# A change to a kernel

A Trainium2 kernel in raw Bass. Each change is traced through the code before it is run; then its result is given, and at the end why.

## The inputs

From the reference program:

~~~python
kernel_name = 'mk_adaln_ffn_d1_seqx_r8_489a11'
~~~

The reference program's inputs, by name, type and shape:

~~~text
x: float32 [8, 128, 256]
cond_2048: float32 [8, 256]
L0_cond_ada_w: float32 [256, 1536]
L0_cond_ada_b: float32 [1536]
L0_cond_qkv_w: float32 [256, 6144]
L0_cond_qkv_b: float32 [6144]
L0_cond_out_w: float32 [2048, 256]
L0_cond_out_b: float32 [256]
L0_cond_ffn_w1: float32 [256, 1024]
L0_cond_ffn_b1: float32 [1024]
L0_cond_ffn_w2: float32 [1024, 256]
L0_cond_ffn_b2: float32 [256]
L0_ffn_W_fc: float32 [1024, 256]
L0_ffn_W_proj: float32 [256, 1024]
~~~

## The kernel

This version passes the check below. Parts that the changes do not touch are left out, as marked.

~~~python
from contextlib import ExitStack
import concourse.bass as bass
from concourse import mybir
F32 = mybir.dt.float32
F32R = mybir.dt.float32r
BF16 = mybir.dt.bfloat16
ALU = mybir.AluOpType
ACT = mybir.ActivationFunctionType
AX = mybir.AxisListType
P = 128
B = 8
D = 256
KD = D // P
H = 16
HG = 4
NG = H // HG
SQ = 4
NQ = B // SQ
TQ = SQ * P
HID = 1024
NC = HID // P
UG = NQ * HG
NU = NG * UG
GROUP = 64
SCALE = float(P) ** -0.5
LN_EPS = 1e-6
RMS_EPS = 2.0 ** -23
CLIP = 172 * 2.0 ** -34
HALF_UP = 257.0 / 512.0
SHIFT1, SCALE1, GATE1, SHIFT2, SCALE2, GATE2 = (KD * n for n in range(6))
# ... lines 31 to 36 left out
BQ, BK, BV, BS, BO, BY = 0, 1, 2, 3, 4, 6
def adaln_block(nc, x, cond, ada_w, ada_b, qkv_w, qkv_b, out_w, out_b, ffn_w1, ffn_b1, ffn_w2, ffn_b2,
                w_fc, w_proj, out):
    ctx = ExitStack()
    with ctx:
        def sb(name, shape, dt=F32):
            return ctx.enter_context(nc.sbuf_tensor(name, shape, dt))
        def sem(name):
            return ctx.enter_context(nc.semaphore(name))
        xt = sb("xt", [P, B, D])
        xr = sb("xr", [P, B, D])
        yT = sb("yT", [P, KD, B * P])
        xfull = sb("xfull", [P, KD, TQ])
        x_hi = sb("x_hi", [P, KD, B * P], F32R)
        x_lo = sb("x_lo", [P, KD, B * P], F32R)
        raw_qk = sb("raw_qk", [P, 2 * KD, HG * P])
        raw_v = sb("raw_v", [P, KD, HG * P])
        raw_o = sb("raw_o", [P, HG, D])
        raw_w2 = sb("raw_w2", [P, NC * D // 2])
        wqk_hi = sb("wqk_hi", [P, 2 * KD, HG * P], F32R)
        wqk_lo = sb("wqk_lo", [P, 2 * KD, HG * P], F32R)
        wv_hi = sb("wv_hi", [P, KD, HG * P], F32R)
        wv_lo = sb("wv_lo", [P, KD, HG * P], F32R)
        wo_hi = sb("wo_hi", [P, HG, D], F32R)
        wo_lo = sb("wo_lo", [P, HG, D], F32R)
        w1_hi = sb("w1_hi", [P, KD * HID], F32R)
        w1_lo = sb("w1_lo", [P, KD * HID], F32R)
        w2_hi = sb("w2_hi", [P, NC * D], F32R)
        w2_lo = sb("w2_lo", [P, NC * D], F32R)
        v_hi = sb("v_hi", [P, B, HG * P], F32R)
        v_lo = sb("v_lo", [P, B, HG * P], F32R)
        q_hi = sb("q_hi", [P, TQ], F32R)
        q_lo = sb("q_lo", [P, TQ], F32R)
        k_hi = sb("k_hi", [P, TQ], F32R)
        k_lo = sb("k_lo", [P, TQ], F32R)
        prob = sb("prob", [P, 2, SQ, P])
        p_split = sb("p_split", [P, SQ, 2, P], F32R)
        o_hi = sb("o_hi", [P, TQ], F32R)
        o_lo = sb("o_lo", [P, TQ], F32R)
# ... lines 76 to 79 left out
        hbuf = sb("hbuf", [P, 2, TQ])
# ... lines 81 to 93 left out
        ident = sb("ident", [P, P])
        ident_bf = sb("ident_bf", [P, P], BF16)
        neg_half = sb("neg_half", [P, SQ])
        stats = sb("stats", [P, 2 * B, 6])
# ... lines 98 to 104 stand in the diff
        rows = t_up[:, :].bitcast(F32)
        crow, arow, brow = rows[0:B, 0:D], rows[0:NA, D:D + P], rows[0:NBIAS - NA, D + P:D + 2 * P]
# ... lines 107 to 116 stand in the diff
        bank += [pv_pair[:, 0:TQ], pv_pair[:, TQ:2 * TQ]]
        bank += [ctx.enter_context(nc.psum_tensor(f"bank{n}", [P, TQ], F32)) for n in range(BY, 8)]
        pv_main, pv_rest = (pv_pair[:, :].rearrange("p (s x t) -> p s x t", s=SQ, x=2)[:, :, n, :] for n in range(2))
        cond_in, arow_in, bias_in, ada1_in, ada2_in = (
            sem(n) for n in ("cond_in", "arow_in", "bias_in", "ada1_in", "ada2_in"))
        x_in = [sem(f"x{n}_in") for n in range(NQ)]
        wqk_in, wv_in, wo_in, tern_in = sem("wqk_in"), sem("wv_in"), sem("wo_in"), sem("tern_in")
        w1_in, w2_in, out_done_dma = sem("w1_in"), sem("w2_in"), sem("out_stored")
        zeroed, ident_set, half_set = sem("zeroed"), sem("ident_set"), sem("half_set")
# ... lines 126 to 129 left out
        mod_a, mod_d, xs_hi, xs_lo = sem("mod_a"), sem("mod_d"), sem("xs_hi"), sem("xs_lo")
        wqk_h, wqk_l, wv_h, wv_l, wo_h, wo_l = (
            sem(n) for n in ("wqk_h", "wqk_l", "wv_h", "wv_l", "wo_h", "wo_l"))
        w1_h, w1_l, w2_h, w2_l = (sem(n) for n in ("w1_h", "w1_l", "w2_h", "w2_l"))
        q_mm, k_mm, s_mm, t_mm, v_mm, pv_mm, out_mm = (
            sem(n) for n in ("q_mm", "k_mm", "s_mm", "t_mm", "v_mm", "pv_mm", "out_mm"))
        q_h, k_h, exp_done, p_h, o_h, v_h = (sem(n) for n in ("q_h", "k_h", "exp_done", "p_h", "o_h", "v_h"))
        o_main = sem("o_main")
        max_done, nb_done, rinv_done, q_l, k_l, p_l, o_l, v_l, y_acc = (
            sem(n) for n in ("max_done", "nb_done", "rinv_done", "q_l", "k_l", "p_l", "o_l", "v_l", "y_acc"))
        norm_done = sem("norm_done")
        t_cast, t_summed, t_scaled, t_thrd, t_cmp, t_q, t_done = (
            sem(n) for n in ("t_cast", "t_summed", "t_scaled", "t_thrd", "t_cmp", "t_q", "t_done"))
        gated, gt_mm, xr_done, xrt_mm, xrT_done = (
            sem(n) for n in ("gated", "gt_mm", "xr_done", "xrt_mm", "xrT_done"))
# ... lines 145 to 153 stand in the diff
        w2_v = ffn_w2.rearrange("(n c p) d -> n p c d", n=2, p=P)
        fc_v = w_fc.rearrange("(g n p) d -> g p n d", g=NG, p=P)
        proj_v = w_proj.rearrange("(m p) (g c) -> g p m c", p=P, g=NG)
        V_AT = {1: (4, 5), 2: (6, 7), 5: (0, 1), 6: (2, 3)}
        W1_AT = {4: (0, 1), 5: (2,), 6: (3,)}
        W2_AT = {2: 0, 3: 1, 6: 2, 7: 3}
# ... lines 160 to 162 left out
        def group_units(G, js, last=False):
            for j in js:
                g, jj = (G, j) if j < UG else (G + 1, j - UG)
                vs = V_AT.get(jj, ())
                if last and jj in (5, 6):
                    vs = ()
# ... lines 169 to 174 stand in the diff
            sp.dma_start(crow, cond).then_inc(cond_in, 16)
            sp.dma_start(arow, ada_b.rearrange("(n p) -> n p", p=P)).then_inc(arow_in, 16)
            sp.dma_start(ada_w1, ada_w[:, 0:2 * D].rearrange("(k p) n -> p k n", p=P)).then_inc(ada1_in, 16)
            sp.dma_start(xt[:, SQ:B, :], x[SQ:B].rearrange("b t d -> t b d")).then_inc(x_in[1], 16)
            for s in range(2):
                sp.dma_start(raw_qk[:, s * KD:(s + 1) * KD, :], qkv_v[0, s]).then_inc(wqk_in, 16)
# ... lines 181 to 215 left out
        def _(pool):
# ... lines 217 to 235 left out
            def w2_lo_part(n):
                s, r = slice(n * TQ, (n + 1) * TQ), slice(n % 2 * TQ, (n % 2 + 1) * TQ)
                lo_part(w2_lo[:, s], raw_w2[:, r], w2_hi[:, s], w2_h, n + 1, w2_l)
            def rstd_of(e):
                s = slice(e * SQ, (e + 1) * SQ)
                pool.wait_ge(mv_done, e + 1)
                nc.gpsimd.tensor_scalar(var_eps[:, s], mv[:, s, 1], LN_EPS, 1.0, ALU.add, ALU.mult).then_inc(ve_done, 1)
                if e == 0:
                    pool.wait_ge(half_set, 1)
                pool.wait_ge(ve_done, e + 1)
                nc.gpsimd.tensor_tensor(rstd[:, s], var_eps[:, s], neg_half[:, :], ALU.pow).then_inc(rstd_done, 1)
            def normalise(i, j):
                pool.wait_ge(rinv_done, i + 1)
                e = prob[:, j % 2, :, :]
                nc.gpsimd.tensor_tensor(e, e, rinv[:, j % 2, :].unsqueeze(2).broadcast_to([P, SQ, P]),
                                        ALU.mult).then_inc(norm_done, 1)
# ... lines 252 to 254 left out
            def ternary_values(G):
                pool.wait_ge(t_q, G + 1)
                dst = t_w[:, G, :] if isinstance(G, int) else t_w[:, bass.ds(G, 1), :].rearrange("p g n -> p (g n)")
                nc.gpsimd.tensor_tensor(dst.rearrange("p (s c) -> p s c", c=GROUP),
                                        t_up[:, :].rearrange("p (s c) -> p s c", c=GROUP),
                                        t_scale[:, :].unsqueeze(2).broadcast_to([P, NS, GROUP]), ALU.mult).then_inc(t_done, 1)
            def unit(G, j, last=False):
                normalise(UG * G + j, j)
                if j == 0:
                    wqk_lo_part(3, HG * G + 4)
                if j == 1:
                    wo_lo_part(0, 2 * G + 1)
# ... lines 267 to 277 stand in the diff
                if j == 5:
                    wqk_lo_part(0, HG * G + HG + 1)
                    wqk_lo_part(1, HG * G + HG + 2)
                if j == 6:
                    wqk_lo_part(2, HG * G + HG + 3)
# ... lines 283 to 291 left out
            with pool.Fori(0, NG - 1) as G:
                for g, j, _, _ in group_units(G, range(2, UG + 2)):
                    unit(g, j)
                    if j == 0:
                        ternary_signs(G)
                    if j == 1:
# ... lines 298 to 318 stand in the diff
                nc.scalar.activation(hi, raw, ACT.Copy).then_inc(hi_sem, 1)
            def wv_hi_part(k, loaded):
# ... lines 321 to 328 left out
            def modulate(e, shift, scale, src):
                quad = e % NQ
                act.wait_ge(xt_done, e + 1)
                act.wait_ge(ada_ready, 1 if e < NQ else 2)
                if e >= 1:
                    act.wait_ge(xs_lo, KD * e)
                for s in range(SQ):
                    b = quad * SQ + s
                    m = nc.scalar.activation(xfull[:, 0, s * P:(s + 1) * P], src[0][:, s * P:(s + 1) * P], ACT.Identity,
                                             bias=ada[:, shift, b:b + 1], scale=ada[:, scale, b:b + 1])
                m.then_inc(mod_a, 1)
                act.wait_ge(mod_a, e + 1)
                hi_part(x_hi[:, 0, cols(quad)], xfull[:, 0, :], xs_hi)
                act.wait_ge(mod_d, e + 1)
                hi_part(x_hi[:, 1, cols(quad)], xfull[:, 1, :], xs_hi)
# ... lines 344 to 357 left out
            def unit(G, j, vs, more, last=False):
# ... lines 359 to 362 left out
                for s in range(SQ):
                    e = nc.scalar.activation(prob[:, j % 2, s, :], bank[BS][:, s * P:(s + 1) * P], ACT.Exp,
                                             bias=nbias[:, j % 2, s:s + 1], scale=SCALE,
                                             accum_out=rowsum[:, j % 2, s:s + 1])
# ... lines 367 to 426 left out
            p_hi_part(NU - 1)
            def copy_xrT(quad):
                act.wait_ge(xrt_mm, quad + 1)
# ... lines 430 to 436 stand in the diff
                n = NC * quad + c
# ... lines 438 to 444 stand in the diff
            def x3_hi(quad):
                for k in range(KD):
                    act.wait_ge(x3_done, KD * quad + k + 1)
# ... lines 448 to 455 stand in the diff
                    x3_hi(0)
# ... lines 457 to 487 stand in the diff
            dve.wait_ge(ident_set, 1)
            nc.vector.tensor_copy(ident_bf[:, :], ident[:, :]).then_inc(ident_set, 1)
            def stats_of(e, src):
                quad = e % NQ
                for s in range(SQ):
                    m = nc.vector.bn_stats(stats[:, e * SQ + s, :], src[:, quad * SQ + s, :])
                m.then_inc(st_done, 1)
                dve.wait_ge(st_done, e + 1)
                for s in range(SQ):
                    m = nc.vector.bn_aggr(mv[:, e * SQ + s, :], stats[:, e * SQ + s, :])
                m.then_inc(mv_done, 1)
            def normalise(e, src):
                quad = e % NQ
                dve.wait_ge(mv_done, e + 1)
                dve.wait_ge(rstd_done, e + 1)
# ... lines 503 to 512 stand in the diff
                quad = e % NQ
                dve.wait_ge(xt_done, e + 1)
                dve.wait_ge(ada_ready, 1 if e < NQ else 2)
                if e:
                    dve.wait_ge(xs_lo, KD * e)
                for s in range(SQ):
                    b = quad * SQ + s
                    m = nc.vector.tensor_scalar(xfull[:, 1, s * P:(s + 1) * P], src[1][:, s * P:(s + 1) * P],
                                                ada[:, scale + 1, b:b + 1], ada[:, shift + 1, b:b + 1], ALU.mult, ALU.add)
                m.then_inc(mod_d, 1)
                dve.wait_ge(mod_d, e + 1)
                split_lo(quad, KD * e)
# ... lines 525 to 529 left out
            def biased_lo(lo, psum, at, hi, ready, count, lo_sem):
                dve.wait_ge(ready, count)
                nc.vector.scalar_tensor_tensor(out=lo[:, :], in0=psum[:, :], scalar=bias[:, bass.ds(at, 1)],
                                               in1=hi[:, :].bitcast(F32), op0=ALU.add, op1=ALU.subtract).then_inc(lo_sem, 1)
            def plain_lo(lo, psum, hi, ready, count, lo_sem):
                dve.wait_ge(ready, count)
                nc.vector.tensor_tensor(lo, psum, hi.bitcast(F32), ALU.subtract).then_inc(lo_sem, 1)
            def v_lo_part(b, count, src=BV):
                plain_lo(v_lo[:, b, :], bank[src][:, :], v_hi[:, b, :], v_h, count, v_l)
            def p_lo_part(i):
                plain_lo(p_split[:, :, 1, :], bank[BV][:, :].rearrange("p (s t) -> p s t", s=SQ), p_split[:, :, 0, :], p_h, i + 1, p_l)
            def o_lo_part(G, j):
                i = UG * G + j
                dve.wait_ge(o_h, i + 1)
                if not isinstance(i, int) or i:
                    dve.wait_ge(o_l, i)
                left, hi, lo = (t.rearrange("p (s t) -> p s t", s=SQ) for t in (pv_left, o_hi[:, :], o_lo[:, :]))
                nc.vector.scalar_tensor_tensor(out=left, in0=pv_main, scalar=bias[:, bass.ds(HG * G + VB + j % HG, 1)],
                                               in1=hi.bitcast(F32), op0=ALU.add, op1=ALU.subtract).then_inc(o_main, 1)
                dve.wait_ge(o_main, i + 1)
                nc.vector.tensor_tensor(lo, pv_rest, left, ALU.add).then_inc(o_l, 1)
            def before(G, j, n):
                return (G, j - n) if j >= n else (G - 1, UG + j - n)
            def accumulate(i, G, quad, last=False):
                dve.wait_ge(out_mm, i + 1)
                dve.wait_ge(y_acc, NQ * G + quad + 1)
# ... lines 556 to 571 left out
            def ternary_scale(G):
# ... lines 573 to 578 left out
                nc.vector.tensor_scalar(t_thr[:, :], t_scale[:, :], HALF_UP, None, ALU.mult).then_inc(t_thrd, 1)
            def ternary_compare(G, sign):
                dve.wait_ge(t_thrd, G + 1)
                w = t_bf[:, :].rearrange("p (s c) -> p s c", c=GROUP)
                dst = (t_up if sign > 0 else t_dn)[:, :].rearrange("p (s c) -> p s c", c=GROUP)
                nc.vector.scalar_tensor_tensor(out=dst, in0=w, scalar=float(sign), in1=t_thr[:, :].unsqueeze(2).broadcast_to([P, NS, GROUP]),
                                               op0=ALU.mult, op1=ALU.is_gt).then_inc(t_cmp, 1)
            def add_residual(quad):
# ... lines 587 to 596 stand in the diff
                dve.wait_ge(s_mm, i + 1)
                nc.vector.tensor_reduce(negmax[:, j % 2, :], bank[BS][:, :].rearrange("p (s t) -> p s t", s=SQ),
                                        axis=AX.X, op=ALU.max, negate=True).then_inc(max_done, 1)
                dve.wait_ge(max_done, i + 1)
                nc.vector.tensor_scalar(nbias[:, j % 2, :], negmax[:, j % 2, :], SCALE, None, ALU.mult).then_inc(nb_done, 1)
                if not isinstance(i, int) or i >= 2:
# ... lines 603 to 615 stand in the diff
                if j == 5:
# ... lines 617 to 624 stand in the diff
                    ternary_compare(G, 1 if j == 4 else -1)
                if vs:
                    v_lo_part(vs[1], v_count(G, j, 1), BQ)
# ... lines 628 to 630 left out
            nc.vector.tensor_copy(condT[:, :, :], bank[7][:, 0:KD * B].rearrange("p (k b) -> p k b", k=KD)).then_inc(small_cp, 1)
# ... lines 632 to 658 left out
            with dve.Fori(0, NG - 1) as G:
                for g, j, vs, more in group_units(G, range(2, UG + 2)):
                    unit(g, j, vs, more)
            for g, j, vs, more in group_units(NG - 1, range(2, UG), last=True):
# ... lines 663 to 669 stand in the diff
            def h_lo_part(quad, c):
                n = NC * quad + c
                plain_lo(v_lo[:, c, :], hbuf[:, n % 2, :], v_hi[:, c, :], h_h, n + 1, h_l)
            def x3_steps(quad):
                def gate(c):
                    def step():
                        if c == 0:
                            dve.wait_ge(f2_mm, quad + 1)
                            dve.wait_ge(xs_lo, KD * (4 + quad))
# ... lines 679 to 683 left out
                def residual(c):
                    def step():
                        dve.wait_ge(f2_gated, KD * quad + c + 1)
                        dve.wait_ge(xrT_done, quad + 1)
                        nc.vector.tensor_tensor(xfull[:, c, :], xfull[:, c, :], yT[:, c, cols(quad)], ALU.add).then_inc(x3_done, 1)
                    return step
                return gate(0), gate(1), residual(0), residual(1)
            for c in range(NC):
                h_lo_part(0, c)
# ... lines 693 to 702 stand in the diff
                if c == 0:
# ... lines 704 to 706 left out
                if c == 2:
                    residual0()
# ... lines 709 to 729 stand in the diff
                for n, (ah, al, bh, bl) in enumerate(terms):
                    nc.tensor.matmul(dst, ah, bh, start=start and n == 0, stop=False)
                    nc.tensor.matmul(dst, ah, bl, start=False, stop=False)
                    m = nc.tensor.matmul(dst, al, bh, start=False, stop=stop and n == len(terms) - 1)
                return m
# ... lines 735 to 772 left out
            def out_product(G, j):
                a, quad = j % HG, j // HG
                pe.wait_ge(o_l, UG * G + j + 1)
                pe.wait_ge(wo_l, 2 * G + 1 + a // 2)
                if a == 0:
                    pe.wait_ge(y_acc, NQ * G + quad + 1)
                for c in range(KD):
                    m = split_mm(bank[BY + c][:, :], [(wo_hi[:, a, c * P:(c + 1) * P], wo_lo[:, a, c * P:(c + 1) * P],
                                                       o_hi[:, :], o_lo[:, :])], start=a == 0, stop=a == HG - 1)
# ... lines 782 to 788 stand in the diff
                scores(i, known and i == 0)
                if not known or i >= 1:
                    transpose_p(i - 1, (j - 1) % 2, None if blocks is None else blocks - 1)
                if more:
                    if blocks is not None:
                        pe.wait_ge(v_l, blocks)
                    qk_products(*((G, j + 1) if j < UG - 1 else (G + 1, 0)))
                if extra:
                    extra()
                VG = G + 1 if j in (5, 6) else G
                if vs:
                    pe.wait_ge(p_l, i)
# ... lines 801 to 808 stand in the diff
            pe.wait_ge(ident_set, 1)
# ... lines 810 to 814 left out
            nc.tensor.transpose(bank[6][:, 0:NA], arow, ident[0:NA, 0:NA]).then_inc(small_t, 1)
            def ada_product(c0, c1, w):
                for c in range(c0, c1):
                    for k in range(KD):
                        m = nc.tensor.matmul(bank[5][:, c * B:(c + 1) * B], w[:, k, (c - c0) * P:(c - c0 + 1) * P],
                                             condT[:, k, :], start=k == 0, stop=k == KD - 1)
# ... lines 821 to 829 stand in the diff
            ada_product(0, GATE1, ada_w1)
# ... lines 831 to 834 left out
            nc.tensor.transpose(bank[4][:, 0:NBIAS - NA], brow, ident[0:NBIAS - NA, 0:NBIAS - NA]).then_inc(small_t, 1)
            pe.wait_ge(xs_lo, KD)
# ... lines 837 to 851 left out
            with pe.Fori(0, NG - 1) as G:
                for g, j, vs, more in group_units(G, range(2, UG + 2)):
                    unit(g, j, vs, more)
            def transpose_y(quad):
# ... lines 856 to 862 stand in the diff
                pe.wait_ge(xr_done, quad + 1)
                for c in range(KD):
# ... lines 865 to 973 stand in the diff
_OUTS = [((8, 128, 256), 'float32')]
# ... lines 975 to 991 left out
~~~

## The check

Each version is built for the chip and then run in the instruction-level simulator with its race detector on. The run must end, and the outputs must be finite and agree with the reference within bounds. A version can fail by a data race, a semaphore race, a deadlock, NaN or inf, wrong values, a read of memory that it has not written, or a refusal by the build. The simulator fills memory that was never written with NaN and refuses most reads of bytes that still belong to an earlier tile.

## Change 1, to the kernel above

~~~diff
--- before.py
+++ after.py
@@ -98,7 +98,7 @@
         mv = sb("mv", [P, 2 * B, 2])
         var_eps = sb("var_eps", [P, 2 * B])
         rstd = sb("rstd", [P, 2 * B])
-        ssq = sb("ssq", [P, B, 2])
+        ones = sb("ones", [P, 2], F32R)
         ms = sb("ms", [P, B])
         rms = sb("rms", [P, B])
         xn = prob[:, :, :, :].rearrange("p a s t -> p (a s t)").rearrange("p (s d) -> p s d", s=SQ)
@@ -107,10 +107,18 @@
         ada_w1 = hbuf[:, :, :]
         ada_w2 = xr[:, :, :].rearrange("p (k a) d -> p k (a d)", k=KD)
         raw_w1 = raw_qk[:, :, :].rearrange("p a b -> p (a b)")
-        relu = raw_qk[:, :, :]
+        xn2 = raw_qk[:, 2:4, :].rearrange("p a b -> p (a b)").rearrange("p (s d) -> p s d", s=SQ)
+        relu = raw_w2[:, :].rearrange("p (n t) -> p n t", n=2)
+        h2 = raw_qk[:, 0:2, :]
+        h2_sum = raw_qk[:, 2:4, :]
+        h2_hi, h2_lo = (q_hi, k_hi), (q_lo, k_lo)
+        w1_chunks, wv_chunks, wo_chunks = (
+            tuple(t.rearrange("p (c t) -> p c t", t=TQ) for t in (hi, lo)) for hi, lo in (
+                (w1_hi[:, :], w1_lo[:, :]),
+                (wv_hi[:, :, :].rearrange("p a b -> p (a b)"), wv_lo[:, :, :].rearrange("p a b -> p (a b)")),
+                (wo_hi[:, :, :].rearrange("p a b -> p (a b)"), wo_lo[:, :, :].rearrange("p a b -> p (a b)"))))
         w1T = wqk_hi[:, :, :].rearrange("p a b -> p (a b)")
         w2T = wqk_lo[:, :, :].rearrange("p a b -> p (a b)")
-        junk = hbuf
         pv_left = hbuf[:, 0, :]
         bank = [ctx.enter_context(nc.psum_tensor(f"bank{n}", [P, TQ], F32)) for n in range(BO)]
         pv_pair = ctx.enter_context(nc.psum_tensor("pv_pair", [P, 2 * TQ], F32))
@@ -145,9 +153,10 @@
         f1_mm, gelu_done, h_h, h_l, f2_mm, f2_gated, x3_done = (
             sem(n) for n in ("f1_mm", "gelu_done", "h_h", "h_l", "f2_mm", "f2_gated", "x3_done"))
         wt_mm, wt_cp = sem("wt_mm"), sem("wt_cp")
-        z_mm, relu_done, sq_done, ssq_done, ht_mm, ht_h, ht_l, y3_mm, fin = (
-            sem(n) for n in ("z_mm", "relu_done", "sq_done", "ssq_done", "ht_mm", "ht_h", "ht_l", "y3_mm", "fin"))
-        ms_done, me_done, rms_done = sem("ms_done"), sem("me_done"), sem("rms_done")
+        relu_done = sem("relu_done")
+        z_mm, r_done, r_h, r_l, sq_done, sq_sum, sum_h, sum_l, sum_mm, y3_mm, fin = (
+            sem(n) for n in ("z_mm", "r_done", "r_h", "r_l", "sq_done", "sq_sum", "sum_h", "sum_l", "sum_mm", "y3_mm", "fin"))
+        ones_set, ms_done, rms_done = sem("ones_set"), sem("ms_done"), sem("rms_done")
         block = ctx.enter_context(nc.Block())
         qkv_v = qkv_w.rearrange("(k p) (s g n) -> g s p k n", p=P, s=3, g=NG)
         out_v = out_w.rearrange("(g a p) d -> g p a d", g=NG, a=HG)
@@ -169,6 +178,12 @@
                 yield g, jj, vs, not (last and jj == UG - 1)
         def cols(quad, s=None):
             return slice(quad * TQ, (quad + 1) * TQ) if s is None else slice((quad * SQ + s) * P, (quad * SQ + s + 1) * P)
+        def hidden(quad, c):
+            if quad == 1:
+                return v_hi[:, c, :], v_lo[:, c, :]
+            if c < 4:
+                return tuple(t[:, c, :] for t in w1_chunks)
+            return tuple(t[:, c % 2, :] for t in (wv_chunks if c < 6 else wo_chunks))
         @block.sync
         def _(sp):
             sp.dma_start(xt[:, 0:SQ, :], x[0:SQ].rearrange("b t d -> t b d")).then_inc(x_in[0], 16)
@@ -267,11 +282,13 @@
                 if j == 2:
                     wo_lo_part(1, 2 * G + 2)
                 if last:
-                    if j in W2_AT:
-                        w2_lo_part(W2_AT[j])
                     if j in (4, 5, 6):
                         for n in W1_AT[j]:
                             w1_lo_part(n)
+                    if j == UG - 2:
+                        rstd_of(2)
+                    if j in W2_AT:
+                        w2_lo_part(W2_AT[j])
                     return
                 if j in (3, 4):
                     wv_lo_part(j - 3, KD * G + KD + j - 2)
@@ -298,21 +315,18 @@
                         ternary_values(G)
             for j in range(2, UG):
                 unit(NG - 1, j, last=True)
-            rstd_of(2)
             ternary_signs(NG - 1)
+            rstd_of(3)
             ternary_values(NG - 1)
-            rstd_of(3)
-            for b in range(B):
-                for n in range(2):
-                    pool.wait_ge(relu_done, 2 * b + n + 1)
-                    r = relu[:, 2 * (b % 2) + n, :]
-                    nc.gpsimd.tensor_tensor(r, r, r, ALU.mult).then_inc(sq_done, 1)
-                pool.wait_ge(ssq_done, 2 * b + 2)
-                nc.gpsimd.tensor_tensor(ms[:, b:b + 1], ssq[:, b, 0:1], ssq[:, b, 1:2], ALU.add).then_inc(ms_done, 1)
-                pool.wait_ge(ms_done, b + 1)
-                nc.gpsimd.tensor_scalar(ms[:, b:b + 1], ms[:, b:b + 1], 1.0 / HID, RMS_EPS, ALU.mult, ALU.add).then_inc(me_done, 1)
-                pool.wait_ge(me_done, b + 1)
-                nc.gpsimd.tensor_tensor(rms[:, b:b + 1], ms[:, b:b + 1], neg_half[:, 0:1], ALU.pow).then_inc(rms_done, 1)
+            for quad in range(NQ):
+                for c in range(1, NC):
+                    pool.wait_ge(sq_done, NC * quad + c + 1)
+                    if c > 1:
+                        pool.wait_ge(sq_sum, (NC - 1) * quad + c - 1)
+                    nc.gpsimd.tensor_tensor(h2_sum[:, quad, :], h2_sum[:, quad, :], h2[:, c % 2, :], ALU.add).then_inc(sq_sum, 1)
+                pool.wait_ge(ms_done, quad + 1)
+                nc.gpsimd.tensor_tensor(rms[:, quad * SQ:(quad + 1) * SQ], ms[:, quad * SQ:(quad + 1) * SQ], neg_half[:, :],
+                                        ALU.pow).then_inc(rms_done, 1)
         @block.scalar
         def _(act):
             def hi_part(hi, raw, hi_sem):
@@ -430,7 +444,6 @@
                 for c in range(KD):
                     m = nc.scalar.activation(yT[:, c, cols(quad)], bank[2 + c][:, :], ACT.Copy)
                 m.then_inc(xrT_done, 1)
-            copy_xrT(0)
             modulate(2, SHIFT2, SCALE2, bank[0:2])
             o_hi_part(NG - 1, UG - 1)
             def ffn1_gelu(quad, c):
@@ -438,7 +451,7 @@
                 act.wait_ge(f1_mm, n + 1)
                 if n >= 2:
                     act.wait_ge(h_l, n - 1)
-                nc.scalar.activation(hbuf[:, n % 2, :], bank[BO + n % 2][:, :], ACT.Gelu,
+                nc.scalar.activation(hbuf[:, n % 2, :], bank[n % 2][:, :], ACT.Gelu,
                                      bias=bias[:, F1B + c:F1B + c + 1]).then_inc(gelu_done, 1)
                 act.wait_ge(gelu_done, n + 1)
                 hi_part(v_hi[:, c, :], hbuf[:, n % 2, :], h_h)
@@ -448,8 +461,12 @@
                     hi_part(x_hi[:, k, cols(quad)], xfull[:, k, :], xs_hi)
             for c in range(NC):
                 ffn1_gelu(0, c)
-            modulate(3, SHIFT2, SCALE2, bank[0:2])
+                if c == 3:
+                    copy_xrT(0)
+            modulate(3, SHIFT2, SCALE2, bank[BO:BO + 2])
             copy_xrT(1)
+            act.wait_ge(half_set, 1)
+            nc.scalar.activation(ones[:, :], neg_half[:, 0:2], ACT.Copy, scale=-2.0).then_inc(ones_set, 1)
             for c in range(NC):
                 ffn1_gelu(1, c)
                 if c == 4:
@@ -457,31 +474,42 @@
             for n in range(4):
                 act.wait_ge(wt_mm, n + 1)
                 dst = (w1T, w2T)[n // 2]
-                hi_part(dst[:, (n % 2) * HID:(n % 2 + 1) * HID], bank[n][:, :].bitcast(BF16), wt_cp)
-            def relu_of(b):
-                for n in range(2):
-                    act.wait_ge(z_mm, 2 * b + n + 1)
-                    if b >= 2:
-                        act.wait_ge(ht_mm, b - 1)
-                        act.wait_ge(ssq_done, 2 * b - 2)
-                    nc.scalar.activation(relu[:, 2 * (b % 2) + n, :], bank[2 * (b % 2) + n][:, :],
-                                         ACT.Relu).then_inc(relu_done, 1)
-            def sum_squares(b):
-                for n in range(2):
-                    act.wait_ge(sq_done, 2 * b + n + 1)
-                    if 2 * b + n >= 1:
-                        act.wait_ge(ssq_done, 2 * b + n)
-                    nc.scalar.activation(junk[:, n, :], relu[:, 2 * (b % 2) + n, :], ACT.Square,
-                                         accum_out=ssq[:, b, n:n + 1]).then_inc(ssq_done, 1)
-            relu_of(0)
+                hi_part(dst[:, (n % 2) * HID:(n % 2 + 1) * HID], bank[2 + n][:, :].bitcast(BF16), wt_cp)
+            def relu_of(quad, c):
+                n = NC * quad + c
+                act.wait_ge(z_mm, n + 1)
+                if n >= 2:
+                    act.wait_ge(r_done, n - 1)
+                nc.scalar.activation(relu[:, n % 2, :], bank[n % 2][:, :], ACT.Relu).then_inc(relu_done, 1)
+            def ternary_hidden(quad, c):
+                n = NC * quad + c
+                act.wait_ge(r_done, n + 1)
+                hi_part(hidden(quad, c)[0], hbuf[:, n % 2, :], r_h)
+                if c:
+                    if c > 2:
+                        act.wait_ge(sq_sum, (NC - 1) * quad + c - 2)
+                    elif quad:
+                        act.wait_ge(sq_sum, (NC - 1) * quad)
+                    dst = h2[:, c % 2, :]
+                else:
+                    dst = h2_sum[:, quad, :]
+                nc.scalar.activation(dst, hbuf[:, n % 2, :], ACT.Square).then_inc(sq_done, 1)
+            def sum_hi(quad):
+                act.wait_ge(sq_sum, (NC - 1) * (quad + 1))
+                hi_part(h2_hi[quad][:, :], h2_sum[:, quad, :], sum_h)
+            relu_of(0, 0)
+            for c in range(NC):
+                if c + 1 < NC:
+                    relu_of(0, c + 1)
+                ternary_hidden(0, c)
             x3_hi(1)
-            for b in range(B):
-                if b + 1 < B:
-                    relu_of(b + 1)
-                sum_squares(b)
-                act.wait_ge(ht_mm, b + 1)
-                for n in range(2):
-                    hi_part(v_hi[:, 2 * (b % 2) + n, :], bank[BO + n][:, :], ht_h)
+            sum_hi(0)
+            relu_of(1, 0)
+            for c in range(NC):
+                if c + 1 < NC:
+                    relu_of(1, c + 1)
+                ternary_hidden(1, c)
+            sum_hi(1)
         @block.vector
         def _(dve):
             nc.vector.memset(yT[:, :, :], 0.0).then_inc(y_acc, 1)
@@ -503,10 +531,11 @@
                 if e:
                     dve.wait_ge(xt_done, e)
                 if e == NQ:
-                    dve.wait_ge(t_mm, NU)
+                    dve.wait_ge(w1_l, 4)
+                xn_e = xn if e < NQ else xn2
                 for s in range(SQ):
                     n = e * SQ + s
-                    m = nc.vector.tensor_scalar(xn[:, s, :], src[:, quad * SQ + s, :], mv[:, n, 0:1], rstd[:, n:n + 1],
+                    m = nc.vector.tensor_scalar(xn_e[:, s, :], src[:, quad * SQ + s, :], mv[:, n, 0:1], rstd[:, n:n + 1],
                                                 ALU.subtract, ALU.mult)
                 m.then_inc(xn_done, 1)
             def modulate(e, shift, scale, src):
@@ -587,10 +616,9 @@
                 dve.wait_ge(gt_mm, quad + 1)
                 for n in range(2):
                     s = slice(quad * SQ + 2 * n, quad * SQ + 2 * n + 2)
-                    m = nc.vector.tensor_tensor(xr[:, s, :].rearrange("p s d -> p (s d)"), bank[n][:, :],
+                    m = nc.vector.tensor_tensor(xr[:, s, :].rearrange("p s d -> p (s d)"), bank[BO + n][:, :],
                                                 xt[:, s, :].rearrange("p s d -> p (s d)"), ALU.add)
                 m.then_inc(xr_done, 1)
-                dve.wait_ge(xr_done, quad + 1)
             def unit(G, j, vs, more, last=False):
                 i = UG * G + j
                 first = isinstance(i, int) and i == 0
@@ -603,13 +631,13 @@
                     o_lo_part(*before(G, j, 2))
                 if not first:
                     p_lo_part(i - 1)
-                if last and j == UG - 1:
-                    add_residual(0)
                 dve.wait_ge(exp_done, i + 1)
                 nc.vector.reciprocal(rinv[:, j % 2, :], rowsum[:, j % 2, :]).then_inc(rinv_done, 1)
                 if more:
                     G1, j1 = (G, j + 1) if j < UG - 1 else (G + 1, 0)
                     biased_lo(q_lo, bank[BQ], HG * G1 + QB + j1 % HG, q_hi, q_h, i + 2, q_l)
+                    if last and j == UG - 2:
+                        add_residual(0)
                     biased_lo(k_lo, bank[BK], HG * G1 + KB + j1 % HG, k_hi, k_h, i + 2, k_l)
                 if vs:
                     v_lo_part(vs[0], v_count(G, j, 0))
@@ -617,8 +645,11 @@
                     accumulate(i - 2, G, 0, last)
                 if j == 1 and not (isinstance(G, int) and G == 0):
                     accumulate(i - 2, G - 1, 1)
+                if last and j == UG - 2:
+                    dve.wait_ge(xr_done, 1)
+                    stats_of(2, xr)
                 if last and j == UG - 1:
-                    stats_of(2, xr)
+                    normalise(2, xr)
                 if j == 3:
                     ternary_scale(G)
                 if j in (4, 7):
@@ -663,7 +694,6 @@
                 unit(g, j, vs, more, last=True)
             p_lo_part(NU - 1)
             o_lo_part(NG - 1, UG - 2)
-            normalise(2, xr)
             modulate(2, SHIFT2, SCALE2, bank[0:2])
             o_lo_part(NG - 1, UG - 1)
             accumulate(NU - 1, NG - 1, 1, last=True)
@@ -693,10 +723,11 @@
                 if c == 0:
                     add_residual(1)
                 if c == 2:
+                    dve.wait_ge(xr_done, 2)
                     stats_of(3, xr)
                 if c == 5:
                     normalise(3, xr)
-            modulate(3, SHIFT2, SCALE2, bank[0:2])
+            modulate(3, SHIFT2, SCALE2, bank[BO:BO + 2])
             gate0, gate1, residual0, residual1 = x3_steps(0)
             for c in range(NC):
                 h_lo_part(1, c)
@@ -709,21 +740,55 @@
                     residual1()
                 if c == 5:
                     split_lo(0, KD * 4)
+            def ternary_r(quad, c):
+                n = NC * quad + c
+                r = relu[:, n % 2, :]
+                dve.wait_ge(relu_done, n + 1)
+                if n >= 2:
+                    dve.wait_ge(sq_done, n - 1)
+                nc.vector.tensor_tensor(hbuf[:, n % 2, :], r, r, ALU.mult).then_inc(r_done, 1)
+            def ternary_r_lo(quad, c):
+                n = NC * quad + c
+                hi, lo = hidden(quad, c)
+                plain_lo(lo, hbuf[:, n % 2, :], hi, r_h, n + 1, r_l)
+            def sum_lo(quad):
+                plain_lo(h2_lo[quad][:, :], h2_sum[:, quad, :], h2_hi[quad][:, :], sum_h, quad + 1, sum_l)
+            def mean_squares(quad):
+                dve.wait_ge(sum_mm, quad + 1)
+                nc.vector.tensor_scalar(ms[:, quad * SQ:(quad + 1) * SQ],
+                                        bank[BY + quad][:, 0:2 * SQ].rearrange("p (s x) -> p s x", x=2)[:, :, 0],
+                                        1.0 / HID, RMS_EPS, ALU.mult, ALU.add).then_inc(ms_done, 1)
+            def finish(b):
+                dve.wait_ge(y3_mm, b + 1)
+                dve.wait_ge(rms_done, b // SQ + 1)
+                nc.vector.scalar_tensor_tensor(out=xr[:, b, :], in0=bank[2 + b % SQ][:, 0:D], scalar=rms[:, b:b + 1],
+                                               in1=xt[:, b, :], op0=ALU.mult, op1=ALU.add).then_inc(fin, 1)
+            for c in range(NC):
+                ternary_r(0, c)
+                if c:
+                    ternary_r_lo(0, c - 1)
+            ternary_r_lo(0, NC - 1)
             for step in x3_steps(1):
                 step()
             split_lo(1, KD * 5)
-            def finish(b):
-                dve.wait_ge(y3_mm, b + 1)
-                dve.wait_ge(rms_done, b + 1)
-                nc.vector.scalar_tensor_tensor(out=xr[:, b, :], in0=bank[BY + b % 2][:, 0:D], scalar=rms[:, b:b + 1],
-                                               in1=xt[:, b, :], op0=ALU.mult, op1=ALU.add).then_inc(fin, 1)
-            for b in range(B):
-                for n in range(2):
-                    p = 2 * (b % 2) + n
-                    plain_lo(v_lo[:, p, :], bank[BO + n][:, :], v_hi[:, p, :], ht_h, 2 * b + n + 1, ht_l)
-                if b:
-                    finish(b - 1)
-            finish(B - 1)
+            for c in range(NC):
+                ternary_r(1, c)
+                if c:
+                    ternary_r_lo(1, c - 1)
+                if c == 1:
+                    sum_lo(0)
+                if c == 3:
+                    mean_squares(0)
+                if c == 5:
+                    finish(0)
+                    finish(1)
+            ternary_r_lo(1, NC - 1)
+            finish(2)
+            finish(3)
+            sum_lo(1)
+            mean_squares(1)
+            for b in range(SQ, B):
+                finish(b)
         @block.tensor
         def _(pe):
             def split_mm(dst, terms, start=True, stop=True):
@@ -782,7 +847,7 @@
                 m.then_inc(out_mm, 1)
             def before(G, j, n):
                 return (G, j - n) if j >= n else (G - 1, UG + j - n)
-            def unit(G, j, vs, more, extra=None):
+            def unit(G, j, vs, more, extra=None, after_pv=None):
                 i = UG * G + j
                 known = isinstance(i, int)
                 blocks = UG * G + SQ + {2: 2, 3: 4, 6: 6, 7: 8}[j] if j in ((2, 3) if known and G == NG - 1 else (2, 3, 6, 7)) else None
@@ -801,8 +866,12 @@
                     v_block(VG, vs[0])
                 if not known or i >= 2:
                     out_product(*before(G, j, 2))
+                if extra:
+                    pe.wait_ge(xr_done, 1)
                 if not known or i >= 1:
                     pv(*before(G, j, 1))
+                if after_pv:
+                    after_pv()
                 if vs:
                     pe.wait_ge(q_l, i + 2)
                     v_block(VG, vs[1], BQ)
@@ -821,9 +890,10 @@
                 m.then_inc(ada_mm, 1)
             def transpose_x(e, dst):
                 pe.wait_ge(xn_done, e + 1)
+                src = xn if e < NQ else xn2
                 for k in range(KD):
                     for s in range(SQ):
-                        m = nc.tensor.transpose(dst[k][:, s * P:(s + 1) * P], xn[:, s, k * P:(k + 1) * P], ident[:, :])
+                        m = nc.tensor.transpose(dst[k][:, s * P:(s + 1) * P], src[:, s, k * P:(k + 1) * P], ident[:, :])
                 m.then_inc(xt_done, 1)
             pe.wait_ge(small_cp, 1)
             pe.wait_ge(ada1_in, 16)
@@ -856,7 +926,7 @@
                 pe.wait_ge(gated, quad + 1)
                 for s in range(SQ):
                     for c in range(KD):
-                        m = nc.tensor.transpose(bank[s // 2][:, (s % 2) * D + c * P:(s % 2) * D + (c + 1) * P],
+                        m = nc.tensor.transpose(bank[BO + s // 2][:, (s % 2) * D + c * P:(s % 2) * D + (c + 1) * P],
                                                 yT[:, c, cols(quad, s)], ident[:, :])
                 m.then_inc(gt_mm, 1)
             def transpose_xr(quad):
@@ -865,109 +935,125 @@
                     for s in range(SQ):
                         m = nc.tensor.transpose(bank[2 + c][:, s * P:(s + 1) * P], xr[:, quad * SQ + s, c * P:(c + 1) * P], ident[:, :])
                 m.then_inc(xrt_mm, 1)
+            def transpose_y0():
+                pe.wait_ge(o_l, NU - 3)
+                transpose_y(0)
             for g, j, vs, more in group_units(NG - 1, range(2, UG), last=True):
-                unit(g, j, vs, more, extra=(lambda: transpose_y(0)) if j == UG - 1 else None)
+                unit(g, j, vs, more, extra=transpose_y0 if j == UG - 2 else None,
+                     after_pv=(lambda: transpose_x(2, bank[0:2])) if j == UG - 1 else None)
             transpose_p(NU - 1, 1)
             out_product(NG - 1, UG - 2)
             pv(NG - 1, UG - 1)
-            transpose_xr(0)
-            transpose_x(2, bank[0:2])
-            out_product(NG - 1, UG - 1)
             def ffn1(quad, c):
                 n = NC * quad + c
                 if n >= 2:
                     pe.wait_ge(gelu_done, n - 1)
-                split_mm(bank[BO + n % 2][:, :],
+                split_mm(bank[n % 2][:, :],
                          [(w1_hi[:, k * HID + c * P:k * HID + (c + 1) * P], w1_lo[:, k * HID + c * P:k * HID + (c + 1) * P],
                            x_hi[:, k, cols(quad)], x_lo[:, k, cols(quad)]) for k in range(KD)]).then_inc(f1_mm, 1)
+            def ffn2_chunk(quad, n, c):
+                if c == 0:
+                    pe.wait_ge(h_l, NC * quad + n + 1)
+                w = slice(n * D + c * P, n * D + (c + 1) * P)
+                m = split_mm(bank[BY + c][:, :], [(w2_hi[:, w], w2_lo[:, w], v_hi[:, n, :], v_lo[:, n, :])],
+                             start=n == 0, stop=n == NC - 1)
+                if n == NC - 1 and c == KD - 1:
+                    m.then_inc(f2_mm, 1)
             def ffn2(quad, c):
                 for n in range(NC):
-                    if c == 0:
-                        pe.wait_ge(h_l, NC * quad + n + 1)
-                    w = slice(n * D + c * P, n * D + (c + 1) * P)
-                    m = split_mm(bank[BY + c][:, :], [(w2_hi[:, w], w2_lo[:, w], v_hi[:, n, :], v_lo[:, n, :])],
-                                 start=n == 0, stop=n == NC - 1)
-                if c == KD - 1:
-                    m.then_inc(f2_mm, 1)
+                    ffn2_chunk(quad, n, c)
             pe.wait_ge(xs_lo, 3 * KD)
             pe.wait_ge(w1_l, 4)
-            pe.wait_ge(o_l, NU)
             for c in range(NC):
                 ffn1(0, c)
+                if c == 1:
+                    out_product(NG - 1, UG - 1)
                 if c == 2:
+                    transpose_xr(0)
+                if c == 5:
                     transpose_y(1)
             pe.wait_ge(w2_l, 4)
             pe.wait_ge(y_acc, NQ * NG + 1)
-            transpose_x(3, bank[0:2])
+            ffn2(0, 0)
+            pe.wait_ge(xr_done, 2)
+            transpose_x(3, bank[BO:BO + 2])
             pe.wait_ge(xrT_done, 1)
             transpose_xr(1)
-            for c in range(KD):
-                ffn2(0, c)
+            ffn2(0, 1)
             pe.wait_ge(xs_lo, 4 * KD)
-            for c in range(NC):
-                ffn1(1, c)
-            pe.wait_ge(t_done, NG)
-            pe.wait_ge(ident_set, 2)
-            pe.wait_ge(xrT_done, 2)
             fc = t_w[:, :, 0:PIECE].rearrange("p g (n d) -> p g n d", n=2)
             proj = t_w[:, :, PIECE:2 * PIECE].rearrange("p g (m c) -> p g m c", m=2)
-            for k in range(KD):
-                dst = bank[k][:, :].bitcast(BF16)
+            def transpose_fc(k):
+                dst = bank[2 + k][:, :].bitcast(BF16)
                 for c in range(NC):
                     m = nc.tensor.transpose(dst[:, c * P:(c + 1) * P], fc[:, c // 2, c % 2, k * P:(k + 1) * P], ident_bf[:, :])
                 m.then_inc(wt_mm, 1)
-            for half in range(2):
-                dst = bank[2 + half][:, :].bitcast(BF16)
+            def transpose_proj(half):
+                dst = bank[4 + half][:, :].bitcast(BF16)
                 for c in range(NC // 2):
                     n = half * (NC // 2) + c
                     for mm in range(KD):
                         m = nc.tensor.transpose(dst[:, c * D + mm * P:c * D + (mm + 1) * P],
                                                 proj[:, n // 2, mm, (n % 2) * P:(n % 2 + 1) * P], ident_bf[:, :])
                 m.then_inc(wt_mm, 1)
+            for c in range(NC):
+                ffn1(1, c)
+                if c == 3:
+                    pe.wait_ge(t_done, NG)
+                    pe.wait_ge(ident_set, 2)
+                    pe.wait_ge(xrT_done, 2)
+                if c in (3, 4):
+                    transpose_fc(c - 3)
+                if c in (5, 6):
+                    transpose_proj(c - 5)
+            def ternary1(quad, c):
+                n = NC * quad + c
+                if n >= 2:
+                    pe.wait_ge(relu_done, n - 1)
+                for k in range(KD):
+                    w = w1T[:, k * HID + c * P:k * HID + (c + 1) * P]
+                    for part in (x_hi, x_lo):
+                        m = nc.tensor.matmul(bank[n % 2][:, :], w, part[:, k, cols(quad)],
+                                             start=k == 0 and part is x_hi, stop=k == KD - 1 and part is x_lo)
+                m.then_inc(z_mm, 1)
+            def ternary2(quad, c, seqs):
+                pe.wait_ge(r_l, NC * quad + c + 1)
+                for s in seqs:
+                    if quad and c == 0:
+                        pe.wait_ge(fin, s + 1)
+                    for n, part in enumerate(hidden(quad, c)):
+                        m = nc.tensor.matmul(bank[2 + s][:, 0:D], part[:, s * P:(s + 1) * P], w2T[:, c * D:(c + 1) * D],
+                                             start=c == 0 and n == 0, stop=c == NC - 1 and n == 1)
+                    if c == NC - 1:
+                        m.then_inc(y3_mm, 1)
+            def sum_squares(quad):
+                pe.wait_ge(sum_l, quad + 1)
+                for s in range(SQ):
+                    for n, part in enumerate((h2_hi[quad], h2_lo[quad])):
+                        m = nc.tensor.matmul(bank[BY + quad][:, 2 * s:2 * s + 2], part[:, s * P:(s + 1) * P], ones[:, :],
+                                             start=n == 0, stop=n == 1)
+                m.then_inc(sum_mm, 1)
             pe.wait_ge(x3_done, KD)
-            for c in range(KD):
-                ffn2(1, c)
-            def ternary1(b):
-                quad = b // SQ
-                if b % SQ == 0:
-                    pe.wait_ge(xs_lo, KD * (5 + quad))
-                if b >= 2:
-                    pe.wait_ge(relu_done, 2 * b - 2)
-                for n in range(2):
-                    dst = bank[2 * (b % 2) + n]
-                    for k in range(KD):
-                        w = w1T[:, k * HID + n * TQ:k * HID + (n + 1) * TQ]
-                        for part in (x_hi, x_lo):
-                            m = nc.tensor.matmul(dst[:, :], part[:, k, b * P:(b + 1) * P], w,
-                                                 start=k == 0 and part is x_hi, stop=k == KD - 1 and part is x_lo)
-                    m.then_inc(z_mm, 1)
-            def transpose_h(b):
-                pe.wait_ge(sq_done, 2 * b + 2)
-                if b:
-                    pe.wait_ge(ht_l, 2 * b)
-                for c in range(NC):
-                    m = nc.tensor.transpose(bank[BO + c // 4][:, (c % 4) * P:(c % 4 + 1) * P],
-                                            relu[:, 2 * (b % 2) + c // 4, (c % 4) * P:(c % 4 + 1) * P], ident[:, :])
-                m.then_inc(ht_mm, 1)
-            def ternary2(b):
-                pe.wait_ge(ht_l, 2 * b + 2)
-                if b >= 2:
-                    pe.wait_ge(fin, b - 1)
-                for c in range(NC):
-                    for part in (v_hi, v_lo):
-                        m = nc.tensor.matmul(bank[BY + b % 2][:, 0:D],
-                                             part[:, 2 * (b % 2) + c // 4, (c % 4) * P:(c % 4 + 1) * P], w2T[:, c * D:(c + 1) * D],
-                                             start=c == 0 and part is v_hi, stop=c == NC - 1 and part is v_lo)
-                m.then_inc(y3_mm, 1)
+            pe.wait_ge(xs_lo, 5 * KD)
             pe.wait_ge(wt_cp, 4)
-            ternary1(0)
-            for b in range(B):
-                if b + 1 < B:
-                    ternary1(b + 1)
-                transpose_h(b)
-                if b:
-                    ternary2(b - 1)
-            ternary2(B - 1)
+            pe.wait_ge(gelu_done, 2 * NC)
+            for n in range(NC):
+                ffn2_chunk(1, n, 0)
+                ffn2_chunk(1, n, 1)
+                ternary1(0, n)
+            for c in range(NC):
+                ternary2(0, c, range(0, 2))
+            pe.wait_ge(xs_lo, 6 * KD)
+            pe.wait_ge(ones_set, 1)
+            for c in range(NC):
+                ternary1(1, c)
+                ternary2(0, c, range(2, 4))
+                if c == 2:
+                    sum_squares(0)
+            for c in range(NC - 1):
+                ternary2(1, c, range(SQ))
+            sum_squares(1)
+            ternary2(1, NC - 1, range(SQ))
 _INS = ['x', 'cond_2048', 'L0_cond_ada_w', 'L0_cond_ada_b', 'L0_cond_qkv_w', 'L0_cond_qkv_b', 'L0_cond_out_w',
         'L0_cond_out_b', 'L0_cond_ffn_w1', 'L0_cond_ffn_b1', 'L0_cond_ffn_w2', 'L0_cond_ffn_b2',
         'L0_ffn_W_fc', 'L0_ffn_W_proj']
~~~

### Trace

1. Hunks in order.
 - Buffers: `ssq` and `junk` go. `ones` [P,2] F32R comes. `xn2` and `h2_sum` are `raw_qk[:, 2:4]`, `h2` is `raw_qk[:, 0:2]`, `relu` is `raw_w2`, and `h2_hi/lo` are q/k buffers. `pv_left = hbuf[:, 0, :]` stays.
 - Semaphores: a new set for the ternary tail; `hidden()` picks w1/wv/wo or v slots.
 - Pool: `rstd_of(2)` moves into the last j=6, `rstd_of(3)` moves ahead of the last `ternary_values`, and a square-sum loop is added.
 - ACT: `copy_xrT(0)` moves to after c=3, gelu reads `bank[n % 2]`, and there is a new tail.
 - DVE: the residual reads `bank[BO + n]`, `add_residual(0)` and `stats_of(2)` move to j=6, `normalise(2)` moves to j=7, and there is a new tail.
 - PE: `transpose_y0` runs in unit 6 and `transpose_x(2)` in unit 7. `pe.wait_ge(o_l, NU)` is deleted. The last `out_product` moves to after c=1, `transpose_xr(0)` to after c=2, and `transpose_y(1)` from c=2 to c=5. The tail is new.

2. `ones`: is it legal and written first? ACT copies `neg_half[:, 0:2]` with scale -2.0 after `half_set`, giving 1.0, and PE waits `ones_set` 1 before using it. Its two columns match the `2 * s:2 * s + 2` output. Closed.

3. `xn2` over raw W1: is the staging still being read? Pool does w1 parts 0, 1 at j=4, 2 at j=5 and 3 at j=6. `normalise(2)` waits `w1_l` 4, and each lo part follows its hi part. Closed by that wait.

4. Unit 6: can `add_residual(0)` block itself? DVE runs `o_lo_part` of unit 4 first (o_l = 29 = NU-3), then q_lo, then waits `gt_mm` 1. PE reaches `transpose_y0` after scores, transpose_p and the q/k products, with `o_l` 29 present. The banks BO, BO+1 are then held until `pe.wait_ge(xr_done, 1)`, which precedes `pv` of unit 5. `gated` 1 is raised in lines left out. The printed part closes.

5. Unit 7: `normalise(2)` needs `rstd_done` 3. Pool at j=6 gives it after `mv_done` 3 from DVE unit 6. `transpose_x(2)` writes banks 0 and 1 after `scores`, which consumes q/k of i=31, so no printed line makes PE wait on its own later work.

6. End of attention, DVE: `modulate(2)`, then `o_lo_part(NG - 1, UG - 1)`. ACT: `modulate(2)`, `o_hi_part(NG - 1, UG - 1)`, then `ffn1_gelu(0, 0)`. The DVE part waits `o_h` 32, writes `left` (`hbuf[:, 0, :]`) with `o_main`, waits `o_main` 32, reads `left` and raises `o_l` to 32. Gelu n=0 writes `hbuf[:, 0, :]`, the same bytes.

7. What orders those two? Gelu n=0 waits only `f1_mm` 1, because `if n >= 2` skips the `h_l` wait. `f1_mm` 1 comes from `ffn1(0, 0)`, which now waits `xs_lo` 6 and `w1_l` 4. `xs_lo` 6 is raised inside DVE's `modulate(2)`, which is before `o_lo_part(31)` is issued. Before the change `pe.wait_ge(o_l, NU)` and the last `out_product`, which waits `o_l` 32 itself, stood in front of `ffn1(0, 0)` and closed this chain.

8. Could another line close it? The moved `out_product` waits `o_l` 32, but it runs at c=1, after `ffn1(0, 0)` has been issued, so it gates only f1_mm from n=2 on. The body of `o_hi_part` is left out, but the DVE part waits on `o_h` 32, which it supplies, so that ACT work cannot wait for `o_l` 32 before supplying it. The ACT lines between it and gelu are printed and hold no wait. The Trainium skill's overview page says the engines run in parallel and are ordered only by semaphores. So ACT's write and DVE's write and read of `hbuf[:, 0, :]` are unordered: a finding.

9. `ffn1(0, c)` loop against DVE. DVE does `h_lo_part(0, 0)` (h_l = 1), then at c=0 `add_residual(1)`, which waits `gt_mm` 2. `gt_mm` 2 comes from `transpose_y(1)`, now behind `ffn1(0, 5)`. That call waits `gelu_done` 4, which needs gelu n=3, which waits `h_l` 2. `h_l` 2 is `h_lo_part(0, 1)`, queued on DVE behind `add_residual(1)`.

10. By count: `ffn1(0, 4)` needs `gelu_done` 3, and gelu n=2 needs `h_l` 1, so that passes. `ffn1(0, 5)` never starts. Under the old placement at c=2 only `gelu_done` 1 was needed. This is a real cycle across PE, ACT and DVE: a second finding, reached several instructions after step 7's.

11. ACT `copy_xrT(0)` after c=3 waits `xrt_mm` 1, from c=2 on PE; it adds no cycle of its own.

12. Ternary tail, quad 1. ACT `ternary_hidden(1, 3)` waits `sq_sum` 8, and Pool's 8th sum follows `rms_done` 1, which needs `ms_done` 1 from DVE at c=3. DVE reaches that with `relu_done` 12, `sq_done` 10 and `r_h` 11, none needing `ternary_hidden(1, 3)`. PE's `sum_squares(0)` at c=2 needs `sum_l` 1 from DVE c=1. No cycle.

13. `h2` slots: c=3 reuses slot 1 after `sq_sum` 1, and quad 1 starts after `sq_sum` 7. `finish(0)` and `finish(1)` need `y3_mm` 2, given by the first `ternary2` loop. `hidden(0, c)` overwrites W1 after `gelu_done` 16 has gated `ternary1`. Closed.

14. Ranking. Two faults stand. The unordered pair on `hbuf[:, 0, :]` exists on every schedule, since no semaphore links the accesses, and it is met at gelu n=0. The hang needs gelu n=0 to n=2 to run first. A race detector working on ordering should therefore report the race before the stop; if it judged only by overlap in time, the hang would be what shows. The forecast is a data race, with deadlock as the alternative.

Verdict before the run: it fails with a data race (chance of passing: 2 in 100).

### Result

The version failed with a data race.

~~~text
RaceCondition: Single-core race (core 0)
WRITE(hbuf) without proper synchronization with prior op READ(hbuf) which is DVE instruction #389, but this WRITE is only synchronized with DVE instructions through #387.
Prior Instruction I-1756 : DVE TensorTensor wait:S[o_main]>=32 out=[dt.float32r@o_lo_set:[[512, 128], [1, 512]]] in=[dt.float32@pv_pair_set+128:[[1024, 128], [256, 4], [1, 128]], dt.float32@hbuf_set:[[1024, 128], [1, 512]]] op=AluOpType.add  update:S[o_l]++1
Current Instruction I-920 : ACT Activation wait:S[f1_mm]>=1 out=[dt.float32@hbuf_set:[[1024, 128], [1, 512]]] in=[dt.float32@bank0_set:[[512, 128], [1, 512]], dt.float32@bias_set+62:[[72, 128], [1, 1]], 1, 0] func=ActivationFunctionType.Gelu  update:S[gelu_done]++1
~~~

## Trying a fix

Steps 6 to 8 found this race: ACT I-920, `ffn1_gelu(0, 0)`, writes `hbuf` on `f1_mm` 1, while DVE #389 (I-1756) reads `pv_left` and raises `o_l`; ACT is ordered only through #387. Steps 9 and 10 give the cycle that `add_residual(1)` would close next.

~~~diff
--- before.py
+++ after.py
@@ -460,4 +460,5 @@
                     act.wait_ge(x3_done, KD * quad + k + 1)
                     hi_part(x_hi[:, k, cols(quad)], xfull[:, k, :], xs_hi)
+            act.wait_ge(o_l, NU)
             for c in range(NC):
                 ffn1_gelu(0, c)
@@ -721,5 +722,5 @@
             for c in range(NC):
                 h_lo_part(0, c)
-                if c == 0:
+                if c == 1:
                     add_residual(1)
                 if c == 2:
~~~

The ACT wait for `o_l` 32 follows `o_hi_part(NG - 1, UG - 1)`, so DVE can supply it, and it covers the read of `pv_left`. With `add_residual(1)` at c=1, `h_l` 2 precedes the wait for `gt_mm` 2, so gelu n=3 and `ffn1(0, 5)` can run. The risk is a further fault in the rebuilt tail or in left-out lines such as those that raise `gated`; the printed counts there close, so a pass is more likely. Chance of passing: 76 in 100.

The patched version failed with a data race.

~~~text
RaceCondition: Single-core race (core 0)
WRITE(hbuf) without proper synchronization with prior op READ(hbuf) which is DVE instruction #434, but this WRITE is only synchronized with DVE instructions through #433.
Prior Instruction I-1840 : DVE TensorTensor wait:S[h_h]>=15 out=[dt.float32r@v_lo_set+3072:[[4096, 128], [1, 512]]] in=[dt.float32@hbuf_set:[[1024, 128], [1, 512]], dt.float32@v_hi_set+3072:[[4096, 128], [1, 512]]] op=AluOpType.subtract  update:S[h_l]++1
Current Instruction I-1844 : DVE TensorTensor wait:S[relu_done]>=1 out=[dt.float32@hbuf_set:[[1024, 128], [1, 512]]] in=[dt.float32@raw_w2_set:[[1024, 128], [1, 512]], dt.float32@raw_w2_set:[[1024, 128], [1, 512]]] op=AluOpType.mult  update:S[r_done]++1
~~~

### A second try, on top of the first

The first fault is gone and another that it hid now shows: the run passes gelu n=0 and `ffn1(0, 5)`. I-1840 is `h_lo_part(1, 6)`; it reads `hbuf` slot 0 and raises `h_l` to 15. I-1844 is `ternary_r(0, 0)`, which writes that slot after `relu_done` 1. The chain back from `relu_done` 1 passes gelu n=15, which waits `h_l` 14, so it reaches #433 and not #434; queue order on DVE does not count. The added `ternary_r` set this off. It needs `h_l`; 16 covers slot 1 too. The same slip returns for most n >= 2: `ternary_r_lo` of n-2 reads the slot, and `sq_done` n-1 comes from ACT, which does not follow that read. A wait for `r_l` n-1 supplies it. Both belong in `ternary_r`, the writer.

~~~diff
--- before.py
+++ after.py
@@ -748,4 +748,7 @@
                 if n >= 2:
                     dve.wait_ge(sq_done, n - 1)
+                    dve.wait_ge(r_l, n - 1)
+                if n == 0:
+                    dve.wait_ge(h_l, 2 * NC)
                 nc.vector.tensor_tensor(hbuf[:, n % 2, :], r, r, ALU.mult).then_inc(r_done, 1)
             def ternary_r_lo(quad, c):
~~~

All 16 `h_lo_part` calls precede `ternary_r(0, 0)`, and `ternary_r_lo` of n-2 precedes `ternary_r` of n, in quad 1 too, so both waits are met by earlier DVE work and add no cycle. Together with `sq_done` they cover every reader of each `hbuf` slot. The rest of the new tail has not yet run; its other reused buffers close through semaphores as printed, though a wrong value or a left-out line could still fail it. Chance of passing: 80 in 100.

The patched version passed the check.

The passing run confirms both patches together. Neither the move of `add_residual(1)` nor any other hunk was tested alone, and the patched version was not run on a chip. The race on `pv_left` is cured; it gives up gelu n=0 overlapping the last `o_lo_part`. A wait on PE before `ffn1(0, 0)` would also serve, holding more. `h_l` 16 orders slot 0 one count beyond its need.

One reading in the second try is false: "which waits `h_l` 14, so it reaches #433". `h_lo_part(1, 5)` raises `h_l` to 14, but `split_lo(0, KD * 4)` stands between it and #434. #433 is therefore likely in `split_lo`, whose body is left out, reached through `pe.wait_ge(xs_lo, 5 * KD)`.

## Why change 1 failed

The first rule comes from the message and the Trainium skill's overview page: a write and another access to the same memory by different engines need a chain of semaphores between them. Before the change, `pe.wait_ge(o_l, NU)` and the same count waited for in the last `out_product`, which then stood ahead of `ffn1(0, 0)`, gave it, holding the first FFN matmul, and so gelu, behind the last read of the scratch. A chip is exposed too: if gelu lands early, `o_lo` is computed from gelu values (not run).

The second rule comes from the second message: between two Vector instructions the check does not take program order as ordering a later write after an earlier read. To pass it, a write to a slot that is used again needs a wait or an explicit drain that follows the slot's last reader, and a count raised by another engine serves only if the chain of waits behind that count includes the read. The Trainium skill's PSUM page describes the Vector queue as strict FIFO, and this pair was not run on a chip, so the waits of the second patch may do no more there than satisfy the check. The `o_l` wait of the first patch orders two engines and is needed on a chip too. Before the change the DVE tail did not write `hbuf`, so no such wait was needed there for `hbuf`.

The trace in hindsight. The forecast was right. Steps 6 to 8 decided it, and the first message names exactly that pair.

Steps 4, 7 and 8 rest partly on left-out lines: the source of `gated`, and the bodies of `split_lo` and `o_hi_part`. The message settles the last two as far as the race goes. Step 5 leaned on the left-out `scores`; the pass of the patched version bears it out.

The cycle in steps 9 and 10 recounts correctly but was not run to its stop. The patched version lacks it: `add_residual(1)` follows `h_lo_part(0, 1)`, so `h_l` 2 comes before the wait for `gt_mm` 2.

The trace did not find the second race. Steps 12 and 13 looked in the tail for cycles and at the `h2` slots and `hidden`, but not at the `hbuf` slots that `ternary_r` writes after DVE's own reads.

To carry over. When a change deletes or delays a wait so that one phase can overlap the next, list every buffer the two phases share, scratch aliases such as `pv_left` on `hbuf` included. For each, check that the first writer of the new phase is still ordered by semaphores, directly or through other engines, after the last reader of the old. To pass this check, that holds, by a wait or an explicit drain, also where both run on one engine such as DVE, and again for each reuse of a slot within the new phase.
